# A change to a kernel

A Trainium2 kernel in raw Bass. Each change is traced through the code before it is run; then its result is given, and at the end why.

## The inputs

From the reference program:

~~~python
kernel_name = 'mk_xattn_seq_d1_seqx_r4_342eec'
_drawn_inputs = setup_inputs
def setup_inputs(seed: int=0):
    np.random.seed(seed)
    _w = jnp.asarray
    def _rec_inputs():
        import jax
        import jax.numpy as jnp
        _rk = jax.random.key(seed)
        x = 7.22e-05 + 1 * jax.random.normal(jax.random.fold_in(_rk, 1), (2, 512, 256), jnp.float32)
        _lenS = 512 - jax.random.randint(jax.random.fold_in(_rk, 7), (2,), 0, max(1, 512 // 4) + 1, jnp.int32)
        _lenS2 = 1024 - jax.random.randint(jax.random.fold_in(_rk, 8), (2,), 0, max(1, 1024 // 4) + 1, jnp.int32)
        _ctx_1024P = jax.random.normal(jax.random.fold_in(_rk, 11), (2, 16, 256), jnp.float32)
        _ctx_1024c = jax.random.dirichlet(jax.random.fold_in(_rk, 511), 0.3 * jnp.ones((16,), jnp.float32), (2, 1024))
        _ctx_1024t = jnp.einsum('bsk,bkd->bsd', _ctx_1024c, _ctx_1024P)
        _ctx_1024t = _ctx_1024t * jax.lax.rsqrt(jnp.mean(jnp.square(_ctx_1024t)) + 1e-12) * 0.953939
        ctx_1024 = 4.13588e-05 + 0.999923 * (_ctx_1024t + 0.3 * jax.random.normal(jax.random.fold_in(_rk, 611), (2, 1024, 256), jnp.float32))
        return (x, ctx_1024)
    x, ctx_1024 = _rec_inputs()
    def _L0_xattn_setup():
        import jax, jax.numpy as jnp
        import numpy as np
        N_HEAD, M_DIM, K_DIM, V_DIM = (16, 256, 64, 64)
        LN_EPS = 1e-05
        key = jax.random.key(seed)
        ks = jax.random.split(key, 10)
        B, L = (4, 512)
        q = jax.random.normal(ks[0], (B, L, M_DIM), dtype=jnp.float32)
        k = jax.random.normal(ks[1], (B, L, M_DIM), dtype=jnp.float32)
        v = jax.random.normal(ks[2], (B, L, M_DIM), dtype=jnp.float32)
        s = 1.0 / np.sqrt(M_DIM)
        W_qs = jax.random.normal(ks[3], (M_DIM, N_HEAD * K_DIM), dtype=jnp.float32) * s
        W_ks = jax.random.normal(ks[4], (M_DIM, N_HEAD * K_DIM), dtype=jnp.float32) * s
        W_vs = jax.random.normal(ks[5], (M_DIM, N_HEAD * V_DIM), dtype=jnp.float32) * s
        fc_w = jax.random.normal(ks[6], (N_HEAD * V_DIM, M_DIM), dtype=jnp.float32) * (1.0 / np.sqrt(N_HEAD * V_DIM))
        fc_b = jnp.zeros((M_DIM,), dtype=jnp.float32)
        ln_g = jnp.ones((M_DIM,), dtype=jnp.float32)
        ln_b = jnp.zeros((M_DIM,), dtype=jnp.float32)
        return {'q': q, 'k': k, 'v': v, 'W_qs': W_qs, 'W_ks': W_ks, 'W_vs': W_vs, 'fc_w': fc_w, 'fc_b': fc_b, 'ln_g': ln_g, 'ln_b': ln_b}
    _L0_xattn_all = _L0_xattn_setup()
    _L0_xattn_in = {k: v for k, v in _L0_xattn_all.items() if k in ('W_qs', 'W_ks', 'W_vs', 'fc_w', 'fc_b', 'ln_g', 'ln_b')}
    del _L0_xattn_all
    return {'x': x, 'ctx_1024': ctx_1024, 'L0_xattn_W_qs': _L0_xattn_in['W_qs'], 'L0_xattn_W_ks': _L0_xattn_in['W_ks'], 'L0_xattn_W_vs': _L0_xattn_in['W_vs'], 'L0_xattn_fc_w': _L0_xattn_in['fc_w'], 'L0_xattn_fc_b': _L0_xattn_in['fc_b'], 'L0_xattn_ln_g': _L0_xattn_in['ln_g'], 'L0_xattn_ln_b': _L0_xattn_in['ln_b']}
def setup_inputs(seed=0):
    import zlib
    import numpy as np
    out = dict(_drawn_inputs(seed))
    spreads = {'L0_xattn_fc_b': (0.0, 0.1), 'L0_xattn_ln_g': (1.0, 0.2), 'L0_xattn_ln_b': (0.0, 0.1)}
    factors = {}
    for name, (base, spread) in spreads.items():
        noise = np.random.default_rng([zlib.crc32(name.encode()), seed]).standard_normal(out[name].shape)
        drawn = base * np.exp(spread * noise) if base else spread * noise
        out[name] = jnp.asarray(drawn.astype(out[name].dtype))
    for name, factor in factors.items():
        out[name] = (out[name] * factor).astype(out[name].dtype)
    return out
~~~

## The kernel

This version passes the check below. Parts that the changes do not touch are left out, as marked.

~~~python
import concourse.bass as bass
from concourse import mybir
from contextlib import ExitStack
F32 = mybir.dt.float32
F32R = mybir.dt.float32r
ALU = mybir.AluOpType
ACT = mybir.ActivationFunctionType
AX = mybir.AxisListType
P = 128
B, LQ, LK, D = 2, 512, 1024, 256
HEADS, DH = 16, 64
CC = D // P
PAIRS = HEADS // 2
PHASES = B * PAIRS
QT = LQ // P
KT = LK // P
RUNS = KT // 2
SWEEPS = 2 * QT
FIRST = SWEEPS
BLOCK = 32
GROUPS = PHASES // 2
SCALE = float(DH) ** -0.5
EPS = 1e-5
PRODUCTS = ((0, 0), (0, 1), (1, 0))
TURNS = CC + 2 * CC
LEFT, RIGHT, EXTRA, SINGLE, HEADS = (1, 0), (1, 2), (0, 1), (2,), (3,)
LAST = PHASES - 1
PENULT = LAST - 1
BEGUN = (0, 1, KT * PENULT + 2, KT * PENULT + 3) + tuple(range(KT * LAST, KT * PHASES))
ROWS = {0: 0, PENULT: 1, LAST: 2}
def seeds_before(c):
    return sum(i not in BEGUN for i in range(c + 1))
def prepares(n):
    return n + 2 if n + 2 < PHASES else None
def values_of(n):
    return n // 2 + 1 if n // 2 + 1 < GROUPS else None
def turned_in(n, block):
    if block == 0:
        return {1: 0, 2: 2, 3: 3, 4: 4, 5: 5}.get(n)
    return 1 if n == 1 and block == 1 else None
def extra_sweeps(n):
    return {0: (2, 1, 1), 1: (0, 1, 0)}.get(n, (0, 0, 0))
def sweep_plan():
    plan, at = {}, FIRST
    for n in range(PHASES):
        between = dict(zip((0, 1, 3), extra_sweeps(n)))
        for r in range(RUNS):
            first = 1 if n == 0 and r == 0 else 0
            for name, count in ((("left", r), 1 - first), (("right", r), 1), (("extra", r), between.get(r, 0))):
                plan[(n, *name)] = [i for i in range(at, at + count) if i < SWEEPS * PHASES]
                at += count
    return plan
SWEEP_PLAN = sweep_plan()
# ... lines 54 to 60 left out
        def swept(place, r, banks, n=n):
            return [(("sweep", s), banks) for s in SWEEP_PLAN[n, place, r]]
# ... lines 63 to 92 left out
ORDER = uses_in_order()
PLACE = dict(ORDER)
USE = {key: i for i, key in enumerate(key for key, _ in ORDER if key[0] != "sweep")}
def uses_before():
    holder, before = {}, {}
    for key, banks in ORDER:
        before[key] = sorted({holder[i] for i in banks if i in holder})
        holder.update((i, (key, at)) for at, i in enumerate(banks))
    return before
BEFORE = uses_before()
def build(nc, x, ctx_in, W_qs, W_ks, W_vs, fc_w, fc_b, ln_g, ln_b, out):
    stack = ExitStack()
    with stack:
        def sb(name, shape, dt=F32):
            return stack.enter_context(nc.sbuf_tensor(name, shape, dt))
        def pb(name, width=512):
            return stack.enter_context(nc.psum_tensor(name, [P, width], F32))
        def sem(name):
            return stack.enter_context(nc.semaphore(name))
# ... lines 112 to 119 left out
        wo = [[sb(f"wo{s}_{part}", [P, D], F32R) for part in ("hi", "lo")] for s in range(2)]
        fcb_row, g_row, b_row = (sb(s, [P, D]) for s in ("fcb_row", "g_row", "b_row"))
        q = [[sb(f"q{s}_{part}", [P, LQ], F32R) for part in ("hi", "lo")] for s in range(3)]
        k = [[sb(f"k{s}_{part}", [P, LK], F32R) for part in ("hi", "lo")] for s in range(3)]
# ... lines 124 to 146 left out
        stats = sb("stats", [P, B * QT, 6])
        meanvar = sb("meanvar", [P, B * QT, 2])
        rstd = sb("rstd", [P, B * QT])
        st = [pb(f"st{i}", 1024) for i in range(2)]
        heads = pb("heads")
        aux = pb("aux", 3 * 512)
        def st_bank(i, head):
            return st[i][:, head * 512:(head + 1) * 512]
        def bank(key):
            at = PLACE[key]
            if at == HEADS:
                return heads
            return aux[:, at[0] * 512:(at[0] + 1) * 512]
        def sweep_bank(s, head):
            if s < FIRST:
                return st_bank(s % 2, head)
            at = PLACE["sweep", s][head]
            return aux[:, at * 512:(at + 1) * 512]
        def last_rows(t):
            return st_bank(t // 2, t % 2)
        x_in = [sem(f"x_in{b}") for b in range(B)]
        ctx_loaded = [sem(f"ctx_loaded{i}") for i in range(2 * B)]
        fcb_in, wqk_in, wv_in, wo_in, gb_in, stored = (
            sem(s) for s in ("fcb_in", "wqk_in", "wv_in", "wo_in", "gb_in", "stored"))
        consts_zero, consts = sem("consts_zero"), sem("consts")
        ones_set = sem("ones_set")
        neg_zero, wide_done = sem("neg_zero"), sem("wide_done")
        y_init = sem("y_init")
        wqk_hi, wqk_split = sem("wqk_hi"), sem("wqk_split")
        wv_hi, wv_split = sem("wv_hi"), sem("wv_split")
        wo_hi, wo_split = sem("wo_hi"), sem("wo_split")
        aux_done = sem("aux_done")
        turned_hi, turned_lo = sem("turned_hi"), sem("turned_lo")
        qk_hi, qk_lo = sem("qk_hi"), sem("qk_lo")
        v_kept = sem("v_kept")
        sweep_done, piece_done = sem("sweep_done"), sem("piece_done")
        neg_turned = sem("neg_turned")
        neg_done, negrow_done = sem("neg_done"), sem("negrow_done")
        max_stored, seed_in, seeded = sem("max_stored"), sem("seed_in"), sem("seeded")
        st_done, exp_done = sem("st_done"), sem("exp_done")
        ksum_done, ksum_last = sem("ksum_done"), sem("ksum_last")
        heads_done, heads_kept, den_kept = sem("heads_done"), sem("heads_kept"), sem("den_kept")
        den_blocks, few_done = sem("den_blocks"), sem("few_done")
        recip_done, norm_done, norm_last = sem("recip_done"), sem("norm_done"), sem("norm_last")
        o_hi, o_lo = sem("o_hi"), sem("o_lo")
        y_done = sem("y_done")
        stats_done, var_done = sem("stats_done"), sem("var_done")
        var_eps, rstd_done = sem("var_eps"), sem("rstd_done")
        centred, ln_done = sem("centred"), sem("ln_done")
        scaled_first, gained_first, ln_first = sem("scaled_first"), sem("gained_first"), sem("ln_first")
        ADDS = KT - 1
        def summed(c):
            n, kt = divmod(c, KT)
            return (ksum_last, ADDS * (n - PENULT) + max(kt, 1)) if n >= PENULT else (ksum_done, ADDS * n + max(kt, 1))
        def emptied(key, at=0):
            kind, n = key[0], key[1]
            return {
                "turn": lambda: (turned_lo, TURNS * n + key[2] + 1),
                "q": lambda: (qk_lo, 3 * n + 1),
                "k": lambda: (qk_lo, 3 * n + 2 + key[2]),
                "v": lambda: (v_kept, QT * n + key[2] + 1),
                "den": lambda: (den_kept, n + 1),
                "out": lambda: (y_done, 2 * n + key[2] + 1),
                "max": lambda: (negrow_done, ROWS[n] + 1),
                "sweep": lambda: (piece_done, 2 * n + 1 + at),
            }[kind]()
        maxima = [nc.dram_tensor(f"maxima{i}", (BLOCK * P,), F32, kind="Internal").ap() for i in range(2)]
        block = stack.enter_context(nc.Block())
        @block.sync
        def _(eng):
            def load_wqk(n):
                at = n % PAIRS * P
                for i, src in enumerate((W_qs, W_ks)):
                    eng.dma_start(wqk_raw[:, i, :, :], src.rearrange("(c p) n -> p c n", p=P)
                                  [:, :, at:at + P]).then_inc(wqk_in, 16)
            def load_wv(g):
                at = g % (GROUPS // B) * 2 * P
                eng.dma_start(wv_raw[:, :, :], W_vs.rearrange("(c p) n -> p c n", p=P)
                              [:, :, at:at + 2 * P]).then_inc(wv_in, 16)
            def load_wo(n):
                at = n % PAIRS * P
                eng.dma_start(wo_raw[:, :], fc_w[at:at + P, :]).then_inc(wo_in, 16)
            def load_x(b):
                eng.dma_start(y[:, b * QT:(b + 1) * QT, :],
                              x[b].rearrange("(p t) d -> p t d", t=QT)).then_inc(x_in[b], 16)
            def load_ctx(b, half):
                t = half * KT // 2
                eng.dma_start(ctx_raw[:, b * KT + t:b * KT + t + KT // 2, :],
                              ctx_in[b].rearrange("(p t) d -> p t d", t=KT)[:, t:t + KT // 2, :]) \
                    .then_inc(ctx_loaded[2 * b + half], 16)
            def row(tile, src):
                return eng.dma_start(tile[:, :], src.rearrange("(a n) -> a n", a=1).broadcast_to([P, D]))
            def spread_max(n):
                eng.wait_ge(neg_turned, n + 1)
                eng.dma_start(maxima[n % 2].rearrange("(j b q) -> b j q", j=BLOCK, b=P // BLOCK),
                              negmax_turned[n % 2][:, :]).then_inc(max_stored, 16)
                eng.wait_ge(max_stored, 16 * (n + 1))
                eng.dma_start(seed[n % 2][:, :, :].rearrange("p h q -> p (h q)"),
                              maxima[n % 2][0:2 * LQ].rearrange("(a n) -> a n", a=1).broadcast_to([P, 2 * LQ])) \
                    .then_inc(seed_in, 16)
# ... lines 247 to 251 left out
            load_wqk(1)
            row(fcb_row, fc_b).then_inc(fcb_in, 16)
            load_wo(0)
            eng.wait_ge(wqk_split, 2)
            load_wqk(2)
            load_x(1)
            load_ctx(1, 0)
            load_ctx(1, 1)
            row(g_row, ln_g).then_inc(gb_in, 16)
            row(b_row, ln_b).then_inc(gb_in, 16)
            spread_max(0)
            for n in range(PHASES):
                if n % 2 == 0 and n // 2 + 1 < GROUPS:
                    eng.wait_ge(wv_split, n // 2 + 1)
                    load_wv(n // 2 + 1)
                if n + 3 < PHASES:
                    eng.wait_ge(wqk_split, n + 3)
                    load_wqk(n + 3)
                if n + 1 < LAST:
                    spread_max(n + 1)
                if n:
                    eng.wait_ge(wo_split, n)
                    load_wo(n)
            out_tiles = [out[b].rearrange("(p t) d -> p t d", t=QT) for b in range(B)]
            eng.wait_ge(ln_first, QT)
            eng.dma_start(out_tiles[0], y[:, 0:QT, :]).then_inc(stored, 16)
            for t in range(QT):
                eng.wait_ge(ln_done, t + 1)
                eng.dma_start(out_tiles[1][:, t, :], y[:, QT + t, :]).then_inc(stored, 16)
            eng.wait_ge(stored, 16 * (1 + QT))
        @block.gpsimd
        def _(eng):
            eng.memset(ident[:, :], 0.0).then_inc(consts_zero, 1)
            eng.wait_ge(consts_zero, 1)
            eng.affine_select(out=ident[:, :], in_=ident[:, :], compare_op=ALU.not_equal, fill=1.0, base=0,
                              pattern=[[-1, P]], channel_multiplier=1).then_inc(consts, 1)
            eng.memset(eps[:, :], EPS)
            eng.memset(power[:, :], -0.5)
            def split_wqk(n):
                eng.wait_ge(wqk_in, 32 * (n + 1))
                hi, lo = wqk[n % 2]
                eng.tensor_copy(hi[:, :, :, :], wqk_raw[:, :, :, :]).then_inc(wqk_hi, 1)
                eng.wait_ge(wqk_hi, n + 1)
                eng.tensor_tensor(lo[:, :, :, :], wqk_raw[:, :, :, :], hi[:, :, :, :].bitcast(F32),
                                  ALU.subtract).then_inc(wqk_split, 1)
            def split_wv(g):
                eng.wait_ge(wv_in, 16 * (g + 1))
                eng.tensor_copy(wv[0][:, :, :], wv_raw[:, :, :]).then_inc(wv_hi, 1)
                eng.wait_ge(wv_hi, g + 1)
                eng.tensor_tensor(wv[1][:, :, :], wv_raw[:, :, :], wv[0][:, :, :].bitcast(F32),
                                  ALU.subtract).then_inc(wv_split, 1)
            def split_wo(n):
                eng.wait_ge(wo_in, 16 * (n + 1))
                if n >= 2:
                    eng.wait_ge(aux_done, USE["out", n - 2, 1] + 1)
                hi, lo = wo[n % 2]
                eng.tensor_copy(hi[:, :], wo_raw[:, :]).then_inc(wo_hi, 1)
                eng.wait_ge(wo_hi, n + 1)
                eng.tensor_tensor(lo[:, :], wo_raw[:, :], hi[:, :].bitcast(F32),
                                  ALU.subtract).then_inc(wo_split, 1)
            def start_y(b):
                eng.wait_ge(aux_done, USE["turn", b, CC - 1] + 1)
                tiles = y[:, b * QT:(b + 1) * QT, :]
                bias = fcb_row[:, :].rearrange("p (o d) -> p o d", o=1).broadcast_to([P, QT, D])
                eng.tensor_tensor(tiles, tiles, bias, ALU.add).then_inc(y_init, 1)
            def add_chunk(n, kt):
                c = KT * n + kt
                eng.wait_ge(exp_done, c + 1)
                if kt == 1 and n >= 2:
                    eng.wait_ge(aux_done, USE["den", n - 2] + 1)
                if kt > 1:
                    eng.wait_ge(ksum_done, ADDS * n + kt - 1)
                left = probs[(c - 1) % 4] if kt == 1 else ksum[n % 2]
                eng.tensor_tensor(ksum[n % 2][:, :, :], left[:, :, :], probs[c % 4][:, :, :],
                                  ALU.add).then_inc(ksum_done, 1)
            def normalise(n):
                eng.wait_ge(heads_kept, n + 1)
                eng.wait_ge(recip_done, n + 1)
                eng.tensor_tensor(o_norm[:, :], o_raw[n % 2][:, :], recip[:, :], ALU.mult).then_inc(norm_done, 1)
            def heads_lo(n):
                eng.wait_ge(o_hi, n + 1)
                hi, lo = o_part[n % 2]
                eng.tensor_tensor(lo[:, :], o_norm[:, :], hi[:, :].bitcast(F32),
                                  ALU.subtract).then_inc(o_lo, 1)
            def deviation(t):
                eng.wait_ge(var_done, t + 1)
                eng.tensor_tensor(rstd[:, t:t + 1], meanvar[:, t, 1:2], eps[:, :], ALU.add).then_inc(var_eps, 1)
                eng.wait_ge(var_eps, t + 1)
                eng.tensor_tensor(rstd[:, t:t + 1], rstd[:, t:t + 1], power[:, :], ALU.pow).then_inc(rstd_done, 1)
            def scale_first(t):
                if t == 0:
                    eng.wait_ge(gb_in, 32)
                eng.tensor_scalar(y[:, t, :], y[:, t, :], meanvar[:, t, 0:1], rstd[:, t:t + 1],
                                  ALU.subtract, ALU.mult).then_inc(scaled_first, 1)
                eng.wait_ge(scaled_first, t + 1)
                eng.tensor_tensor(y[:, t, :], y[:, t, :], g_row[:, :], ALU.mult).then_inc(gained_first, 1)
                eng.wait_ge(gained_first, t + 1)
                eng.tensor_tensor(y[:, t, :], y[:, t, :], b_row[:, :], ALU.add).then_inc(ln_first, 1)
            def heads_lo_last(t):
                tokens = slice(t * P, (t + 1) * P)
                eng.wait_ge(o_hi, LAST + t + 1)
                hi, lo = o_part[LAST % 2]
                eng.tensor_tensor(lo[:, tokens], o_norm[:, tokens], hi[:, tokens].bitcast(F32),
                                  ALU.subtract).then_inc(o_lo, 1)
            split_wqk(0)
            eng.wait_ge(consts, 1)
            eng.tensor_tensor(mask[:, :, :],
                              ident[:, 0:QT].rearrange("p (q o) -> p q o", o=1).broadcast_to([P, QT, P]),
                              ident[:, DH:DH + QT].rearrange("p (q o) -> p q o", o=1).broadcast_to([P, QT, P]),
                              ALU.add).then_inc(consts, 1)
            split_wv(0)
            split_wqk(1)
            eng.wait_ge(fcb_in, 16)
            start_y(0)
            eng.wait_ge(aux_done, USE["k", 0, 1] + 1)
            split_wqk(2)
            for n in range(PHASES):
                if n >= 2:
                    normalise(n - 2)
                if n == PENULT:
                    scale_first(0)
                    scale_first(1)
                if n % 2 == 0 and n // 2 + 1 < GROUPS:
                    eng.wait_ge(aux_done, USE["v", n // 2, QT - 1] + 1)
                    split_wv(n // 2 + 1)
                if n < PENULT:
                    add_chunk(n, 1)
                if n + 3 < PHASES:
                    eng.wait_ge(aux_done, USE["k", n + 1, 1] + 1)
                    split_wqk(n + 3)
                if n < PENULT:
                    add_chunk(n, 2)
                    add_chunk(n, 3)
                if n >= 2:
                    heads_lo(n - 2)
                if n:
                    split_wo(n - 1)
                if n == PENULT:
                    scale_first(2)
                    scale_first(3)
                if n == 2:
                    start_y(1)
                if n < PENULT:
                    for kt in range(4, KT):
                        add_chunk(n, kt)
                if n in (PAIRS + 2, PAIRS + 3):
                    deviation(2 * (n - PAIRS - 2))
                    deviation(2 * (n - PAIRS - 2) + 1)
            normalise(LAST - 1)
            heads_lo(LAST - 1)
            split_wo(LAST)
            for t in range(QT):
                heads_lo_last(t)
            for t in range(QT, B * QT):
                deviation(t)
        @block.tensor
        def _(eng):
            def take(key):
                for other, at in BEFORE[key]:
                    eng.wait_ge(*emptied(other, at))
                return bank(key)
            def turn(b, g):
                to = take(("turn", b, g))
                if g < CC:
                    src, tile0, c = y, b * QT, g
                    eng.wait_ge(x_in[b], 16)
                else:
                    half, c = divmod(g - CC, CC)
                    src, tile0 = ctx_raw, b * KT + half * KT // 2
                    eng.wait_ge(ctx_loaded[2 * b + half], 16)
                for i in range(4):
                    last = nc.tensor.transpose(to[:, i * P:(i + 1) * P], src[:, tile0 + i, c * P:(c + 1) * P],
                                               ident[:, :])
                last.then_inc(aux_done, 1)
            def project(key, which, acts, at):
                to = take(key)
                n = key[1]
                for i, (a, b) in enumerate(PRODUCTS):
                    for c in range(CC):
                        last = nc.tensor.matmul(to[:, :], wqk[n % 2][a][:, which, c, :], acts[b][:, c, at:at + 512],
                                                start=(i == 0 and c == 0),
                                                stop=(i == len(PRODUCTS) - 1 and c == CC - 1))
                last.then_inc(aux_done, 1)
            def project_q(n):
                eng.wait_ge(wqk_split, n + 1)
                eng.wait_ge(turned_lo, TURNS * (n // PAIRS) + CC)
                project(("q", n), 0, xT, n // PAIRS * LQ)
            def project_k(n, half):
                eng.wait_ge(turned_lo, TURNS * (n // PAIRS) + CC + CC * (half + 1))
                project(("k", n, half), 1, cT, n // PAIRS * LK + half * 512)
            def project_v(g, j, tiles=(0, 1)):
                key = ("v", g, j)
                to = take(key) if 0 in tiles else bank(key)
                b = g // (GROUPS // B)
                if j == 0:
                    eng.wait_ge(turned_lo, TURNS * (b + 1))
                    eng.wait_ge(wv_split, g + 1)
                for t in tiles:
                    at = b * LK + (2 * j + t) * P
                    for i, (wp, ap) in enumerate(PRODUCTS):
                        for c in range(CC):
                            last = nc.tensor.matmul(to[:, t * 2 * P:(t + 1) * 2 * P], cT[ap][:, c, at:at + P],
                                                    wv[wp][:, c, :], start=(i == 0 and c == 0),
                                                    stop=(i == len(PRODUCTS) - 1 and c == CC - 1))
                if 1 in tiles:
                    last.then_inc(aux_done, 1)
            def sweep(s):
                n, i = divmod(s, SWEEPS)
# ... lines 460 to 464 left out
                if s >= FIRST:
                    take(("sweep", s))
                elif s >= 2:
                    eng.wait_ge(piece_done, 2 * (s - 1))
                qh, kh = q[n % 3][0], k[n % 3][0]
                for head in range(2):
                    rows = slice(head * DH, (head + 1) * DH)
                    last = nc.tensor.matmul(sweep_bank(s, head), qh[rows, qt * P:(qt + 1) * P],
                                            kh[rows, half * 512:(half + 1) * 512], start=True, stop=True)
                last.then_inc(sweep_done, 1)
            def max_rows(n):
                to = take(("max", n))
                eng.wait_ge(wide_done, ROWS[n] + 1)
                nc.tensor.transpose(to[:, 0:P], negmax_wide[:, :], ident[:, :]).then_inc(aux_done, 1)
            def begin_scores(c):
                if c == 0:
                    eng.wait_ge(piece_done, 2 * FIRST)
                    eng.wait_ge(ones_set, 2)
                    eng.wait_ge(negrow_done, 1)
                elif c == KT * PENULT + 2:
                    eng.wait_ge(negrow_done, 2)
                elif c == KT * LAST:
                    eng.wait_ge(negrow_done, 3)
                if c >= 2:
                    eng.wait_ge(exp_done, c - 1)
                for head in range(2):
                    rows = slice(head * DH, (head + 1) * DH)
                    nc.tensor.matmul(st_bank(c % 2, head), ones_r[rows, :],
                                     negrow[rows, :, :].rearrange("p t c -> p (t c)"),
                                     start=True, stop=False, skip_group_check=True)
            def scores(c):
# ... lines 496 to 498 left out
                if c in BEGUN:
                    begin_scores(c)
                else:
                    eng.wait_ge(seeded, seeds_before(c))
                (qh, ql), (kh, kl) = q[n % 3], k[n % 3]
                keys = slice(kt * P, (kt + 1) * P)
                for left, right in ((kh, qh), (kl, qh), (kh, ql)):
                    for head in range(2):
                        rows = slice(head * DH, (head + 1) * DH)
                        last = nc.tensor.matmul(st_bank(c % 2, head), left[rows, keys], right[rows, :],
                                                start=False, stop=left is kh and right is ql, skip_group_check=True)
# ... lines 510 to 525 left out
            def denominators(n):
                to = take(("den", n))
                eng.wait_ge(*summed(KT * n + KT - 1))
                for head in range(2):
                    last = nc.tensor.matmul(to[head * DH:(head + 1) * DH, :], ones[:, :], ksum[n % 2][:, head, :],
                                            start=True, stop=True)
                last.then_inc(aux_done, 1)
            def begin_last_rows(t):
                if t == 0:
                    eng.wait_ge(exp_done, KT * PHASES)
                    eng.wait_ge(o_lo, LAST)
                    eng.wait_ge(wo_split, LAST)
                eng.wait_ge(y_done, 2 * (LAST - 2) + t // 2 + 1)
                for i, (a, b) in enumerate(PRODUCTS):
                    nc.tensor.matmul(last_rows(t)[:, 0:D], o_part[(LAST - 1) % 2][a][:, t * P:(t + 1) * P],
                                     wo[(LAST - 1) % 2][b][:, :], start=(i == 0), stop=False, skip_group_check=True)
                nc.tensor.matmul(last_rows(t)[:, 0:D], ident[:, :], y[:, QT + t, :], start=False, stop=False,
                                 skip_group_check=True)
            def add_last_heads(t):
                if t == 0:
                    eng.wait_ge(wo_split, PHASES)
                eng.wait_ge(o_lo, LAST + t + 1)
                for i, (a, b) in enumerate(PRODUCTS):
                    last = nc.tensor.matmul(last_rows(t)[:, 0:D], o_part[LAST % 2][a][:, t * P:(t + 1) * P],
                                            wo[LAST % 2][b][:, :], start=False, stop=(i == len(PRODUCTS) - 1),
                                            skip_group_check=True)
                last.then_inc(aux_done, 1)
            def project_out(n, half):
                to = take(("out", n, half))
                if half == 0:
                    eng.wait_ge(o_lo, n + 1)
                    eng.wait_ge(wo_split, n + 1)
                for t in range(2):
                    tokens = slice((2 * half + t) * P, (2 * half + t + 1) * P)
                    for i, (a, b) in enumerate(PRODUCTS):
                        last = nc.tensor.matmul(to[:, t * D:(t + 1) * D], o_part[n % 2][a][:, tokens], wo[n % 2][b][:, :],
                                                start=(i == 0), stop=(i == len(PRODUCTS) - 1))
                last.then_inc(aux_done, 1)
            eng.wait_ge(consts, 1)
            for g in range(QT):
# ... lines 566 to 578 left out
            def run(n, r):
                c = KT * n + 2 * r
                for s in SWEEP_PLAN[n, "left", r]:
                    sweep(s)
                scores(c)
                scores(c + 1)
                for s in SWEEP_PLAN[n, "right", r]:
                    sweep(s)
            def half_values(n, r):
                first = KT * n + (r // 2) * 4
                times_v(first)
                times_v(first + 1)
                for s in SWEEP_PLAN[n, "extra", r]:
                    sweep(s)
                times_v(first + 2)
                times_v(first + 3)
            def two_values(n, kt):
                times_v(KT * n + kt)
                times_v(KT * n + kt + 1)
# ... lines 598 to 655 left out
        def _(eng):
            def turn_hi(b, g):
                key = ("turn", b, g)
                eng.wait_ge(aux_done, USE[key] + 1)
                if g < CC:
                    to = xT[0][:, g, b * LQ:(b + 1) * LQ]
                else:
                    half, c = divmod(g - CC, CC)
                    to = cT[0][:, c, b * LK + half * 512:b * LK + (half + 1) * 512]
                nc.scalar.activation(to, bank(key)[:, :], ACT.Copy).then_inc(turned_hi, 1)
            def q_hi(n):
                eng.wait_ge(aux_done, USE["q", n] + 1)
                nc.scalar.activation(q[n % 3][0][:, :], bank(("q", n))[:, :], ACT.Copy, scale=SCALE).then_inc(qk_hi, 1)
            def k_hi(n, half):
                key = ("k", n, half)
                eng.wait_ge(aux_done, USE[key] + 1)
                nc.scalar.activation(k[n % 3][0][:, half * 512:(half + 1) * 512], bank(key)[:, :], ACT.Copy) \
                    .then_inc(qk_hi, 1)
            def keep_v(g, j):
                key = ("v", g, j)
                eng.wait_ge(aux_done, USE[key] + 1)
                nc.scalar.activation(v[g % 2][:, 2 * j:2 * j + 2, :],
                                     bank(key)[:, :].rearrange("p (t n) -> p t n", t=2), ACT.Copy).then_inc(v_kept, 1)
            def keep_heads(n):
                eng.wait_ge(heads_done, n + 1)
                if n >= 2:
                    eng.wait_ge(norm_done, n - 1)
                nc.scalar.activation(o_raw[n % 2][:, :], heads[:, :], ACT.Copy).then_inc(heads_kept, 1)
            def keep_denominators(n):
                eng.wait_ge(aux_done, USE["den", n] + 1)
                if n:
                    eng.wait_ge(den_blocks, n)
                nc.scalar.activation(den[:, :], bank(("den", n))[:, :], ACT.Copy).then_inc(den_kept, 1)
            def heads_hi(n):
                eng.wait_ge(norm_done, n + 1)
                nc.scalar.activation(o_part[n % 2][0][:, :], o_norm[:, :], ACT.Copy).then_inc(o_hi, 1)
            def heads_hi_last(t):
                tokens = slice(t * P, (t + 1) * P)
                eng.wait_ge(norm_last, t + 1)
                nc.scalar.activation(o_part[LAST % 2][0][:, tokens], o_norm[:, tokens], ACT.Copy).then_inc(o_hi, 1)
            def exps(c):
                if c >= 4:
                    eng.wait_ge(*summed(c - 4))
                eng.wait_ge(st_done, c + 1)
                nc.scalar.activation(probs[c % 4][:, :, :], st[c % 2][:, :].rearrange("p (h q) -> p h q", h=2),
                                     ACT.Exp).then_inc(exp_done, 1)
            def seed_scores(c):
                n, kt = divmod(c, KT)
                if n >= PHASES or c in BEGUN:
                    return
                if kt == 0 or c == 2:
                    eng.wait_ge(seed_in, 16 * (n + 1))
                eng.wait_ge(exp_done, c - 1)
                nc.scalar.activation(st[c % 2][:, :].rearrange("p (h q) -> p h q", h=2), seed[n % 2][:, :, :],
                                     ACT.Copy).then_inc(seeded, 1)
            eng.dma_start(y[:, 0:QT, :], x[0].rearrange("(p t) d -> p t d", t=QT)).then_inc(x_in[0], 16)
            eng.dma_start(ctx_raw[:, 0:QT, :], ctx_in[0].rearrange("(p t) d -> p t d", t=KT)[:, 0:QT, :]) \
# ... lines 713 to 744 left out
                seed_scores(c + 4)
                seed_scores(c + 5)
                if n >= 2:
                    heads_hi(n - 2)
                if n:
                    keep_denominators(n - 1)
                exps(c + 4)
                exps(c + 5)
                if values_of(n):
                    keep_v(values_of(n), 2 * (n % 2))
                if turned_in(n, 1) is not None:
                    turn_hi(1, turned_in(n, 1))
                seed_scores(c + 6)
                seed_scores(c + 7)
                if values_of(n):
                    keep_v(values_of(n), 2 * (n % 2) + 1)
                exps(c + 6)
                exps(c + 7)
                seed_scores(c + 8)
                seed_scores(c + 9)
                if n == LAST:
                    heads_hi(n - 1)
            for t in range(QT):
                heads_hi_last(t)
        @block.vector
        def _(eng):
            nc.vector.memset(ones[:, :], 1.0).then_inc(ones_set, 1)
            nc.vector.memset(negmax_wide[:, :], 0.0).then_inc(neg_zero, 1)
            nc.vector.memset(negmax[:, :].bitcast(F32), 0.0).then_inc(neg_zero, 1)
            nc.vector.memset(ones_r[:, :].bitcast(F32), 1.0).then_inc(ones_set, 1)
            def turn_lo(b, g):
                key = ("turn", b, g)
                if g < CC:
                    hi, lo = (part[:, g, b * LQ:(b + 1) * LQ] for part in xT)
                else:
                    half, c = divmod(g - CC, CC)
                    hi, lo = (part[:, c, b * LK + half * 512:b * LK + (half + 1) * 512] for part in cT)
                eng.wait_ge(turned_hi, TURNS * b + g + 1)
                nc.vector.tensor_tensor(lo, bank(key)[:, :], hi.bitcast(F32), ALU.subtract).then_inc(turned_lo, 1)
            def q_lo(n):
                eng.wait_ge(qk_hi, 3 * n + 1)
                hi, lo = q[n % 3]
                nc.vector.scalar_tensor_tensor(lo[:, :], bank(("q", n))[:, :], SCALE, hi[:, :].bitcast(F32),
                                               ALU.mult, ALU.subtract).then_inc(qk_lo, 1)
            def k_lo(n, half):
                eng.wait_ge(qk_hi, 3 * n + 2 + half)
                hi, lo = (part[:, half * 512:(half + 1) * 512] for part in k[n % 3])
                nc.vector.tensor_tensor(lo, bank(("k", n, half))[:, :], hi.bitcast(F32), ALU.subtract) \
                    .then_inc(qk_lo, 1)
            def pieces(s):
# ... lines 795 to 803 left out
                if s < FIRST:
                    both = st[s % 2][:, :]
                else:
                    at = PLACE["sweep", s][0]
                    both = aux[:, at * 512:(at + 2) * 512]
                nc.vector.tensor_reduce(piece[n % 2][:, half, :, qt], both.rearrange("p (h k) -> p h k", h=2),
                                        AX.X, ALU.max, negate=True).then_inc(piece_done, 2)
            def piece_of_head(s, head):
                n, i = divmod(s, SWEEPS)
                half, qt = divmod(i, QT)
                eng.wait_ge(sweep_done, s + 1)
                nc.vector.tensor_reduce(piece[n % 2][:, half, head:head + 1, qt], sweep_bank(s, head),
                                        AX.X, ALU.max, negate=True).then_inc(piece_done, 1)
            def join_max(n):
                eng.wait_ge(piece_done, 2 * SWEEPS * (n + 1))
                if n == 0:
                    eng.wait_ge(neg_zero, 2)
                else:
                    eng.wait_ge(neg_turned, n)
                nc.vector.tensor_reduce(negmax[:, 0:2 * QT].rearrange("p (h c) -> p h c", h=2),
                                        piece[n % 2][:, :, :, :].rearrange("p f h t -> p h t f"),
                                        AX.X, ALU.min).then_inc(neg_done, 1)
            def turn_max(n):
                eng.wait_ge(neg_done, n + 1)
                if n >= 2:
                    eng.wait_ge(max_stored, 16 * (n - 1))
                nc.vector.transpose(negmax_turned[n % 2][:, :], negmax[:, :].bitcast(F32)).then_inc(neg_turned, 1)
            def widen_max(n):
                eng.wait_ge(neg_done, n + 1)
                if n == PENULT:
                    eng.wait_ge(aux_done, USE["max", 0] + 1)
                elif n:
                    eng.wait_ge(aux_done, USE["max", n - 1] + 1)
                nc.vector.tensor_copy(negmax_wide[:, :].rearrange("p (h c) -> p h c", h=2)[:, :, 0:QT],
                                      negmax[:, 0:2 * QT].bitcast(F32).rearrange("p (h c) -> p h c", h=2)) \
                    .then_inc(wide_done, 1)
            def mask_max(n):
                eng.wait_ge(aux_done, USE["max", n] + 1)
                if n == LAST:
                    eng.wait_ge(st_done, KT * PENULT + 4)
                elif n:
                    eng.wait_ge(st_done, 2)
                else:
                    eng.wait_ge(consts, 2)
                rows = bank(("max", n))[:, 0:P].rearrange("p (o c) -> p o c", o=1).broadcast_to([P, QT, P])
                nc.vector.tensor_tensor(negrow[:, :, :], rows, mask[:, :, :], ALU.mult).then_inc(negrow_done, 1)
            def reciprocals(n):
                if n == LAST:
                    eng.wait_ge(aux_done, USE["den", n] + 1)
                    src = bank(("den", n))
                else:
                    eng.wait_ge(den_kept, n + 1)
                    src = den
# ... lines 857 to 866 left out
            def normalise_last(t):
                tokens = slice(t * P, (t + 1) * P)
                if t == 0:
                    eng.wait_ge(heads_done, PHASES)
                    eng.wait_ge(recip_done, PHASES)
                    eng.wait_ge(o_lo, LAST)
                nc.vector.tensor_tensor(o_norm[:, tokens], heads[:, tokens], recip[:, tokens],
                                        ALU.mult).then_inc(norm_last, 1)
            def add_chunk(n, kt):
                c = KT * n + kt
                eng.wait_ge(exp_done, c + 1)
                if kt == 1:
                    eng.wait_ge(aux_done, USE["den", n - 2] + 1)
                if kt > 1:
                    eng.wait_ge(ksum_last, ADDS * (n - PENULT) + kt - 1)
                left = probs[(c - 1) % 4] if kt == 1 else ksum[n % 2]
                nc.vector.tensor_tensor(ksum[n % 2][:, :, :], left[:, :, :], probs[c % 4][:, :, :],
                                        ALU.add).then_inc(ksum_last, 1)
            def add_y(n, half):
                key = ("out", n, half)
                b = n // PAIRS
                eng.wait_ge(aux_done, USE[key] + 1)
                if n % PAIRS == 0:
                    eng.wait_ge(y_init, b + 1)
                else:
                    eng.wait_ge(y_done, 2 * (n - 1) + half + 1)
                tiles = y[:, b * QT + 2 * half:b * QT + 2 * half + 2, :]
                nc.vector.tensor_tensor(tiles, bank(key)[:, :].rearrange("p (t d) -> p t d", d=D), tiles,
                                        ALU.add).then_inc(y_done, 1)
            def row_statistics(t):
                if t >= QT:
                    eng.wait_ge(aux_done, USE["row", t - QT] + 1)
                rows = y[:, t, :] if t < QT else last_rows(t - QT)[:, 0:D]
                nc.vector.bn_stats(stats[:, t, :], rows).then_inc(stats_done, 1)
            def row_moments(t):
                eng.wait_ge(stats_done, t + 1)
                nc.vector.bn_aggr(meanvar[:, t, :], stats[:, t, :]).then_inc(var_done, 1)
            def centre(t):
                if t == QT:
                    eng.wait_ge(gb_in, 32)
                eng.wait_ge(var_done, t + 1)
                nc.vector.scalar_tensor_tensor(y[:, t, :], last_rows(t - QT)[:, 0:D], meanvar[:, t, 0:1], g_row[:, :],
                                               ALU.subtract, ALU.mult).then_inc(centred, 1)
            def scale_rows(t):
                eng.wait_ge(rstd_done, t + 1)
                eng.wait_ge(centred, t - QT + 1)
                nc.vector.scalar_tensor_tensor(y[:, t, :], y[:, t, :], rstd[:, t:t + 1], b_row[:, :],
                                               ALU.mult, ALU.add).then_inc(ln_done, 1)
            for g in range(TURNS):
                turn_lo(0, g)
            q_lo(0)
            k_lo(0, 0)
            pieces(0)
            pieces(1)
            k_lo(0, 1)
            for s in range(2, FIRST):
                pieces(s)
            join_max(0)
            turn_max(0)
            widen_max(0)
            mask_max(0)
            q_lo(1)
            k_lo(1, 0)
            for n in range(PHASES):
                s = {at[1:]: sweeps for at, sweeps in SWEEP_PLAN.items() if at[0] == n}
                def swept(*places):
                    for place, r in places:
                        for i in s[place, r]:
                            pieces(i)
                def adds(first, count):
                    if n >= PENULT:
                        for kt in range(first, first + count):
                            add_chunk(n, kt)
                swept(("left", 0), ("right", 0))
# ... lines 941 to 944 left out
                if n == 0:
# ... lines 946 to 949 left out
                    pieces(s["extra", 0][1])
                elif prepares(n):
                    q_lo(n + 2)
                    if turned_in(n, 0) is not None:
# ... lines 954 to 981 left out
                    join_max(1)
                    turn_max(1)
                if n:
                    reciprocals(n - 1)
                adds(4, 2)
                if turned_in(n, 1) is not None:
                    turn_lo(1, turned_in(n, 1))
                if n >= 2 and n < LAST:
                    add_y(n - 2, 0)
                    add_y(n - 2, 1)
                if n == PENULT:
                    mask_max(LAST)
                swept(("left", 3), ("right", 3))
                adds(6, 2)
                if n == LAST:
                    add_y(n - 2, 0)
                    add_y(n - 2, 1)
                swept(("extra", 3))
            reciprocals(LAST)
            for t in range(QT):
                normalise_last(t)
            for t in range(QT):
                row_statistics(QT + t)
                row_moments(QT + t)
                centre(QT + t)
                if t:
                    scale_rows(QT + t - 1)
            scale_rows(B * QT - 1)
_INS = ['x', 'ctx_1024', 'L0_xattn_W_qs', 'L0_xattn_W_ks', 'L0_xattn_W_vs', 'L0_xattn_fc_w', 'L0_xattn_fc_b',
        'L0_xattn_ln_g', 'L0_xattn_ln_b']
def kernel(**inputs):
    import numpy as _np
    import concourse.bacc as _bacc
    from concourse import mybir as _mybir
    from concourse.bass_utils import run_bass_kernel_spmd as _run
    nc = _bacc.Bacc("TRN2", target_bir_lowering=False, num_devices=1)
    arrays, args = {}, []
    for name in _INS:
        a = _np.ascontiguousarray(inputs[name])
        arrays[f"in_{name}"] = a
        args.append(nc.dram_tensor(f"in_{name}", a.shape, _mybir.dt.from_np(a.dtype), kind="ExternalInput").ap())
    args.append(nc.dram_tensor("out_0", (B, LQ, D), _mybir.dt.float32, kind="ExternalOutput").ap())
    build(nc, *args)
    r = _run(nc, [arrays], core_ids=[0])
    return r.results[0]["out_0"]
~~~

## The check

Each version is built for the chip and then run in the instruction-level simulator with its race detector on. The run must end, and the outputs must be finite and agree with the reference within bounds. A version can fail by a data race, a semaphore race, a deadlock, NaN or inf, wrong values, a read of memory that it has not written, or a refusal by the build. The simulator fills memory that was never written with NaN and refuses most reads of bytes that still belong to an earlier tile.

## Change 1, to the kernel above

~~~diff
--- before.py
+++ after.py
@@ -193,6 +193,7 @@
         stats_done, var_done = sem("stats_done"), sem("var_done")
         var_eps, rstd_done = sem("var_eps"), sem("rstd_done")
         centred, ln_done = sem("centred"), sem("ln_done")
+        rows_kept, ln_second = sem("rows_kept"), sem("ln_second")
         scaled_first, gained_first, ln_first = sem("scaled_first"), sem("gained_first"), sem("ln_first")
         ADDS = KT - 1
         def summed(c):
@@ -275,8 +276,8 @@
             out_tiles = [out[b].rearrange("(p t) d -> p t d", t=QT) for b in range(B)]
             eng.wait_ge(ln_first, QT)
             eng.dma_start(out_tiles[0], y[:, 0:QT, :]).then_inc(stored, 16)
-            for t in range(QT):
-                eng.wait_ge(ln_done, t + 1)
+            for t, (finished, count) in enumerate(((ln_done, 1), (ln_second, 1), (ln_done, 2), (ln_done, 3))):
+                eng.wait_ge(finished, count)
                 eng.dma_start(out_tiles[1][:, t, :], y[:, QT + t, :]).then_inc(stored, 16)
             eng.wait_ge(stored, 16 * (1 + QT))
         @block.gpsimd
@@ -347,6 +348,15 @@
                 eng.tensor_tensor(y[:, t, :], y[:, t, :], g_row[:, :], ALU.mult).then_inc(gained_first, 1)
                 eng.wait_ge(gained_first, t + 1)
                 eng.tensor_tensor(y[:, t, :], y[:, t, :], b_row[:, :], ALU.add).then_inc(ln_first, 1)
+            def finish_rows(t):
+                eng.wait_ge(rows_kept, 1)
+                eng.wait_ge(rstd_done, t + 1)
+                eng.tensor_scalar(y[:, t, :], y[:, t, :], meanvar[:, t, 0:1], rstd[:, t:t + 1],
+                                  ALU.subtract, ALU.mult).then_inc(scaled_first, 1)
+                eng.wait_ge(scaled_first, QT + 1)
+                eng.tensor_tensor(y[:, t, :], y[:, t, :], g_row[:, :], ALU.mult).then_inc(gained_first, 1)
+                eng.wait_ge(gained_first, QT + 1)
+                eng.tensor_tensor(y[:, t, :], y[:, t, :], b_row[:, :], ALU.add).then_inc(ln_second, 1)
             def heads_lo_last(t):
                 tokens = slice(t * P, (t + 1) * P)
                 eng.wait_ge(o_hi, LAST + t + 1)
@@ -402,8 +412,11 @@
             split_wo(LAST)
             for t in range(QT):
                 heads_lo_last(t)
-            for t in range(QT, B * QT):
-                deviation(t)
+            deviation(QT)
+            deviation(QT + 1)
+            finish_rows(QT + 1)
+            deviation(QT + 2)
+            deviation(QT + 3)
         @block.tensor
         def _(eng):
             def take(key):
@@ -766,6 +779,8 @@
                     heads_hi(n - 1)
             for t in range(QT):
                 heads_hi_last(t)
+            eng.wait_ge(aux_done, USE["row", 1] + 1)
+            nc.scalar.activation(y[:, QT + 1, :], last_rows(1)[:, 0:D], ACT.Copy).then_inc(rows_kept, 1)
         @block.vector
         def _(eng):
             nc.vector.memset(ones[:, :], 1.0).then_inc(ones_set, 1)
@@ -894,9 +909,11 @@
                 nc.vector.tensor_tensor(tiles, bank(key)[:, :].rearrange("p (t d) -> p t d", d=D), tiles,
                                         ALU.add).then_inc(y_done, 1)
             def row_statistics(t):
-                if t >= QT:
+                if t == QT + 1:
+                    eng.wait_ge(rows_kept, 1)
+                elif t >= QT:
                     eng.wait_ge(aux_done, USE["row", t - QT] + 1)
-                rows = y[:, t, :] if t < QT else last_rows(t - QT)[:, 0:D]
+                rows = y[:, t, :] if t < QT or t == QT + 1 else last_rows(t - QT)[:, 0:D]
                 nc.vector.bn_stats(stats[:, t, :], rows).then_inc(stats_done, 1)
             def row_moments(t):
                 eng.wait_ge(stats_done, t + 1)
@@ -909,7 +926,7 @@
                                                ALU.subtract, ALU.mult).then_inc(centred, 1)
             def scale_rows(t):
                 eng.wait_ge(rstd_done, t + 1)
-                eng.wait_ge(centred, t - QT + 1)
+                eng.wait_ge(centred, max(t - QT, 1))
                 nc.vector.scalar_tensor_tensor(y[:, t, :], y[:, t, :], rstd[:, t:t + 1], b_row[:, :],
                                                ALU.mult, ALU.add).then_inc(ln_done, 1)
             for g in range(TURNS):
@@ -1003,10 +1020,12 @@
             for t in range(QT):
                 row_statistics(QT + t)
                 row_moments(QT + t)
-                centre(QT + t)
-                if t:
-                    scale_rows(QT + t - 1)
-            scale_rows(B * QT - 1)
+                if t != 1:
+                    centre(QT + t)
+                if t == 2:
+                    scale_rows(QT)
+            scale_rows(QT + 2)
+            scale_rows(QT + 3)
 _INS = ['x', 'ctx_1024', 'L0_xattn_W_qs', 'L0_xattn_W_ks', 'L0_xattn_W_vs', 'L0_xattn_fc_w', 'L0_xattn_fc_b',
         'L0_xattn_ln_g', 'L0_xattn_ln_b']
 def kernel(**inputs):
~~~

### Trace

1. The hunks in order, with QT = 4, so batch 1 holds tiles 4 to 7:
   - Two new semaphores, `rows_kept` and `ln_second`.
   - SP: the four stores of `out_tiles[1]` wait on (`ln_done`,1), (`ln_second`,1), (`ln_done`,2), (`ln_done`,3).
   - Pool: new `finish_rows(t)`, which rewrites `y[:, t, :]` in three steps using `meanvar`, `rstd`, `g_row` and `b_row`. It increments `scaled_first`, `gained_first` and `ln_second`.
   - Pool tail: deviation 4, 5, finish_rows(5), deviation 6, 7.
   - ACT tail: a wait on `aux_done` for row 1, then a Copy from `last_rows(1)` to `y[:, 5, :]`, raising `rows_kept`.
   - DVE `row_statistics`: tile 5 waits on `rows_kept` and reads `y`.
   - DVE `scale_rows`: the `centred` threshold becomes `max(t - QT, 1)`.
   - DVE tail: no centre or scale for tile 5; the scale of tile 4 moves to t == 2; 6 and 7 come last.

2. ACT source operand. `last_rows(t)` is `st_bank(t // 2, t % 2)`. Row 0 is st[0] columns 0..511, row 1 is st[0] columns 512..1023, and rows 2 and 3 are the halves of st[1]. A 512-column fp32 half is 2 KiB, one bank. Can ACT and DVE meet in one bank? DVE touches `last_rows(0)`, `last_rows(2)` and `last_rows(3)`. Tile 5 now reads `y`, and `centre(5)` is gone, so bank row 1 has ACT as its only reader. Before that, DVE's last use of the st tensors is in the sweeps with s < 8, long past.

3. Can PE still be writing row 1's bank? `add_last_heads(1)` puts `aux_done` on its last matmul, and ACT waits for `USE["row", 1] + 1`. The Trainium skill's PSUM page says matmuls start and complete in program order, so that count covers row 1's accumulation. The other rows' matmuls go to other banks. ACT's own earlier Exp reads of st[0] were covered by `exp_done >= KT * PHASES` before `begin_last_rows(0)` wrote. The PE tail that calls these helpers is not printed, but the DVE wait on the same count served the same bank before.

4. ACT destination: `y[:, 5, :]` is fp32 SBUF, [128, 256], legal. Who else has touched those bytes?
   - SP's `load_x(1)` and Pool's `start_y(1)` came first; DVE's `add_y` waited on `y_init`.
   - Tile 5 lies in half 0 of batch 1. The last `add_y` is for n = LAST - 2 = 13, half 0, giving `y_done` 27. `begin_last_rows(1)` waits for 2*13 + 0 + 1 = 27. Could a later `add_y` write tile 5? Half 1 covers tiles 6 and 7, and n = 14, 15 are not added there.
   - PE itself reads `y[:, QT + 1, :]` through the `ident` matmul in `begin_last_rows(1)`. That must precede `add_last_heads(1)`, which accumulates with `start=False` on the group it opened. PE completion order then puts the read before the `aux_done` count that ACT awaits. The write-after-read is ordered, and so, through PE, are the `add_y` writes.

5. DVE statistics for tile 5. `row_statistics(5)` waits `rows_kept >= 1`, which rides on the Copy itself, so the data are in. It raises `stats_done` to 6 if the order is tiles 0..7; tiles 0..3 come in lines not all printed, but the index scheme is unchanged. `row_moments(5)` waits for 6 and raises `var_done` to 6.

6. Pool. `deviation(4)` waits `var_done` 5, and `deviation(5)` waits 6; `rstd_done` becomes 5, then 6. `finish_rows(5)` waits `rows_kept` 1 and `rstd_done` 6. Is the in-place `tensor_scalar` ordered after DVE's read of `y[:, 5, :]`? The chain is bn_stats, `stats_done` 6, bn_aggr, `var_done` 6, Pool. Yes. It is ordered after ACT's write by `rows_kept`. `meanvar[:, 5, 0:1]` comes under `var_done` 6, and `rstd[:, 5:6]` under `rstd_done` 6.

7. Counts on reused semaphores. `scale_first(0..3)` leaves `scaled_first`, `gained_first` and `ln_first` at 4. In `finish_rows`, `scaled_first` goes to 5 and the wait is QT + 1 = 5; the same holds for `gained_first`. Each is raised by Pool alone, with every earlier increment already waited for. `ln_first` is not touched, so SP's wait for 4 still means batch 0. Is a `gb_in` wait missing? `scale_first(0)` on this same engine waited for 32 before, which was both rows' full count. The operand form is the one `scale_first` uses: SBUF only, so no PSUM operand on Pool.

8. `centred` on DVE. Increments: centre(4) 1, centre(6) 2, centre(7) 3. Thresholds: scale_rows(4) max(0,1) = 1, scale_rows(6) 2, scale_rows(7) 3. Each is the count of its own tile. Could scale_rows(4) at t == 2 need the newer 2? It reads tile 4 only, so 1 is enough. The removed `scale_rows(5)` took with it a wait on `rstd_done` 6 and a `centred` wait; the later scale_rows(6) waits for `rstd_done` 7 itself.

9. `ln_done`: tile 4 makes 1, tile 6 makes 2, tile 7 makes 3. SP stores t = 0 at `ln_done` 1, t = 1 at `ln_second` 1, t = 2 at 2, t = 3 at 3. Each store reads a finished tile, and `ln_second` sits on Pool's last write. Stores number 1 + 4, and the final wait is 80, which is reachable.

10. Does a cycle form? ACT's Copy waits on PE row 1, which waits on `o_lo` LAST + 2 from `heads_lo_last(1)`. That needs `o_hi` from `heads_hi_last(1)`, which ACT issues before the Copy, and `norm_last`, which DVE raises before its statistics. Pool's four `heads_lo_last` calls precede the deviations. DVE at t = 1 waits on ACT only. At t = 2 scale_rows(4) waits `rstd_done` 5, from deviation(4), whose `var_done` 5 is already up. Pool's finish_rows(5) needs only tile 5's values. deviation(6) needs `var_done` 7, raised before scale_rows(4); deviation(7) needs 8, raised at t = 3 before scale_rows(6). Nothing closes.

11. Concurrent use by Pool and DVE while finish_rows runs: Pool writes `y` tile 5, `rstd` columns 6 and 7; DVE writes tiles 4, 6 and 7, `stats` and `meanvar` columns 6 and 7. `g_row` and `b_row` are read only. Disjoint bytes. DVE no longer writes tile 5.

12. Values: tile 5 becomes ((y - mean) * rstd) * g + b, the same as the centred form up to rounding. The Copy is fp32 with an fp32 output. Semaphores grow by two to some sixty; no buffer grows.

13. No fault was met. The riskiest new access is ACT's overwrite of `y[:, 5, :]`, which PE reads as a matmul operand. It is closed by `eng.wait_ge(aux_done, USE["row", 1] + 1)` with PE's in-order completion. The next is Pool's in-place rewrite, closed by the `var_done` wait in `deviation(5)`. The forecast is a pass, with the unprinted PE tail as the small remaining doubt.

Verdict before the run: it passes the check (chance of passing: 93 in 100).

### Result

The version passed the check.

## Why change 1 passed

A near version failed with a data race:

~~~text
RaceCondition: Single-core race (core 0)
READ(rstd) without proper synchronization with prior op WRITE(rstd) which is Pool instruction #248, but this READ is only synchronized with Pool instructions through #247.
Prior Instruction I-854 :  PL TensorTensor wait:S[var_eps]>=6 out=[dt.float32@rstd_set+5:[[8, 128], [1, 1]]] in=[dt.float32@rstd_set+5:[[8, 128], [1, 1]], dt.float32@power_set:[[1, 128], [1, 1]]] op=AluOpType.pow  update:S[rstd_done]++1
[cut]
~~~

From that version to this one:

~~~diff
--- before.py
+++ after.py
@@ -351,4 +351,5 @@
             def finish_rows(t):
                 eng.wait_ge(rows_kept, 1)
+                eng.wait_ge(rstd_done, t + 1)
                 eng.tensor_scalar(y[:, t, :], y[:, t, :], meanvar[:, t, 0:1], rstd[:, t:t + 1],
                                   ALU.subtract, ALU.mult).then_inc(scaled_first, 1)
~~~

The place that could most easily break is on Pool, where `deviation(QT + 1)` is followed at once by `finish_rows(QT + 1)`. The first ends with the `ALU.pow` write of `rstd[:, t:t + 1]`, raising `rstd_done`; the second reads that column as the scalar of its `tensor_scalar`. Issue order on one engine did not satisfy the checker. `eng.wait_ge(rstd_done, t + 1)` keeps it right: for t = 5 it waits for 6, the count that this write raises.

The near version differs only by lacking that line. Its message names the write, I-854, a Pool TensorTensor on `rstd_set+5` with `ALU.pow` and wait `var_eps` >= 6, and says the READ is synchronized only through Pool instruction #247, while the write is #248. The message does not print the reader; it is likely the `tensor_scalar` in `finish_rows`.

The rule that decides comes from the message: a read on the same engine, here Pool, needs a wait or an explicit drain covering the write. The Trainium skill's GPSIMD page states a narrower hazard, a core reading partitions that a different core wrote. Here both operands start at the same partition with one value per partition, so that page does not show stale data; the effect on a chip is not run.

In the kernel before the change, `scale_rows` on DVE read this column behind `eng.wait_ge(rstd_done, t + 1)`.

The trace in hindsight. The forecast was right. Step 6 decided it: it asked what orders `rstd[:, 5:6]` and answered `rstd_done` 6, the very wait that the near version lacks. Step 13 ranked ACT's overwrite of `y[:, 5, :]` first and Pool's rewrite second, naming the `var_done` wait for the latter; that wait does order the rewrite after `bn_stats`, but the adjacent `rstd` read was the tighter place. Steps 3 and 4 lean on the left-out PE tail for the calls of `begin_last_rows` and `add_last_heads`, and step 5 on left-out calls for tiles 0 to 3. The pass settles those doubts for the simulator only.

To carry over. When a tail stage moves to the engine that produces its per-partition scalar, check that the consumer still has a wait or an explicit drain that covers the producer's write for that tile, even though both now sit on one queue.
